# DLRM tower: one explicit event order for all engines, gram evacuation shared between ScalarE and VectorE, and the gram turn split from the pair sums

A Trainium2 kernel in raw Bass, reviewed for correctness before it was run.

## The reference

~~~python
import numpy as np
import jax
import jax.numpy as jnp
def _softmax(x, axis=-1):
    return jax.nn.softmax(x, axis=axis)
def _gelu(x):
    return jax.nn.gelu(x, approximate=True)
def _silu(x):
    return jax.nn.silu(x)
def _sigmoid(x):
    return jax.nn.sigmoid(x)
def _layernorm(x, axis=-1, eps=1e-05):
    m = jnp.mean(x, axis=axis, keepdims=True)
    v = jnp.var(x, axis=axis, keepdims=True)
    return (x - m) / jnp.sqrt(v + eps)
def _scatter_add(tgt, idx, src, axis=0):
    return tgt.at[idx].add(src)
def _segment_sum(src, seg, n):
    return jax.ops.segment_sum(src, seg, n)
kernel_name = 'mk_dlrm_tower_d1_rec_r8_be10d7'
def setup_inputs(seed: int=0):
    np.random.seed(seed)
    _w = jnp.asarray
    def _rec_inputs():
        import jax
        import jax.numpy as jnp
        _tk = jax.random.key(seed)
        ids = jnp.stack([jax.random.randint(jax.random.fold_in(_tk, 200 + f), (2048,), 0, v, jnp.int32) for f, v in enumerate([125000, 1000, 12500, 12500, 12500, 12500, 12500, 12500, 12500, 1250, 12500, 12500, 1000, 1000, 1000, 1250, 1000, 1000, 1000, 1250, 1000, 1250, 1000, 1000, 1000, 1000])], axis=1)
        tbl_0 = 0.05 * jax.random.normal(jax.random.fold_in(_tk, 500 + 0), (125000, 128), jnp.float32)
        tbl_1 = 0.05 * jax.random.normal(jax.random.fold_in(_tk, 500 + 1), (1000, 128), jnp.float32)
        tbl_2 = 0.05 * jax.random.normal(jax.random.fold_in(_tk, 500 + 2), (12500, 128), jnp.float32)
        tbl_3 = 0.05 * jax.random.normal(jax.random.fold_in(_tk, 500 + 3), (12500, 128), jnp.float32)
        tbl_4 = 0.05 * jax.random.normal(jax.random.fold_in(_tk, 500 + 4), (12500, 128), jnp.float32)
        tbl_5 = 0.05 * jax.random.normal(jax.random.fold_in(_tk, 500 + 5), (12500, 128), jnp.float32)
        tbl_6 = 0.05 * jax.random.normal(jax.random.fold_in(_tk, 500 + 6), (12500, 128), jnp.float32)
        tbl_7 = 0.05 * jax.random.normal(jax.random.fold_in(_tk, 500 + 7), (12500, 128), jnp.float32)
        tbl_8 = 0.05 * jax.random.normal(jax.random.fold_in(_tk, 500 + 8), (12500, 128), jnp.float32)
        tbl_9 = 0.05 * jax.random.normal(jax.random.fold_in(_tk, 500 + 9), (1250, 128), jnp.float32)
        tbl_10 = 0.05 * jax.random.normal(jax.random.fold_in(_tk, 500 + 10), (12500, 128), jnp.float32)
        tbl_11 = 0.05 * jax.random.normal(jax.random.fold_in(_tk, 500 + 11), (12500, 128), jnp.float32)
        tbl_12 = 0.05 * jax.random.normal(jax.random.fold_in(_tk, 500 + 12), (1000, 128), jnp.float32)
        tbl_13 = 0.05 * jax.random.normal(jax.random.fold_in(_tk, 500 + 13), (1000, 128), jnp.float32)
        tbl_14 = 0.05 * jax.random.normal(jax.random.fold_in(_tk, 500 + 14), (1000, 128), jnp.float32)
        tbl_15 = 0.05 * jax.random.normal(jax.random.fold_in(_tk, 500 + 15), (1250, 128), jnp.float32)
        tbl_16 = 0.05 * jax.random.normal(jax.random.fold_in(_tk, 500 + 16), (1000, 128), jnp.float32)
        tbl_17 = 0.05 * jax.random.normal(jax.random.fold_in(_tk, 500 + 17), (1000, 128), jnp.float32)
        tbl_18 = 0.05 * jax.random.normal(jax.random.fold_in(_tk, 500 + 18), (1000, 128), jnp.float32)
        tbl_19 = 0.05 * jax.random.normal(jax.random.fold_in(_tk, 500 + 19), (1250, 128), jnp.float32)
        tbl_20 = 0.05 * jax.random.normal(jax.random.fold_in(_tk, 500 + 20), (1000, 128), jnp.float32)
        tbl_21 = 0.05 * jax.random.normal(jax.random.fold_in(_tk, 500 + 21), (1250, 128), jnp.float32)
        tbl_22 = 0.05 * jax.random.normal(jax.random.fold_in(_tk, 500 + 22), (1000, 128), jnp.float32)
        tbl_23 = 0.05 * jax.random.normal(jax.random.fold_in(_tk, 500 + 23), (1000, 128), jnp.float32)
        tbl_24 = 0.05 * jax.random.normal(jax.random.fold_in(_tk, 500 + 24), (1000, 128), jnp.float32)
        tbl_25 = 0.05 * jax.random.normal(jax.random.fold_in(_tk, 500 + 25), (1000, 128), jnp.float32)
        _rk = jax.random.fold_in(_tk, 7)
        r_dense_x = -0.000514642 + 1.00011 * jax.random.normal(jax.random.fold_in(_rk, 101), (2048, 128), jnp.float32)
        W_top1 = 0.0456912 * jax.random.normal(jax.random.fold_in(_tk, 801), (479, 512), jnp.float32)
        W_top2 = 0.0441942 * jax.random.normal(jax.random.fold_in(_tk, 802), (512, 256), jnp.float32)
        W_top3 = 0.0625 * jax.random.normal(jax.random.fold_in(_tk, 803), (256, 1), jnp.float32)
        b_top1 = jnp.zeros((512,), jnp.float32)
        b_top2 = jnp.zeros((256,), jnp.float32)
        return (r_dense_x, ids, tbl_0, tbl_1, tbl_2, tbl_3, tbl_4, tbl_5, tbl_6, tbl_7, tbl_8, tbl_9, tbl_10, tbl_11, tbl_12, tbl_13, tbl_14, tbl_15, tbl_16, tbl_17, tbl_18, tbl_19, tbl_20, tbl_21, tbl_22, tbl_23, tbl_24, tbl_25, W_top1, b_top1, W_top2, b_top2, W_top3)
    r_dense_x, ids, tbl_0, tbl_1, tbl_2, tbl_3, tbl_4, tbl_5, tbl_6, tbl_7, tbl_8, tbl_9, tbl_10, tbl_11, tbl_12, tbl_13, tbl_14, tbl_15, tbl_16, tbl_17, tbl_18, tbl_19, tbl_20, tbl_21, tbl_22, tbl_23, tbl_24, tbl_25, W_top1, b_top1, W_top2, b_top2, W_top3 = _rec_inputs()
    def _L0_rec_setup():
        import jax, jax.numpy as jnp
        import numpy as np
        F = 26
        D = 128
        B = 2048
        _TRIU_I, _TRIU_J = np.triu_indices(F + 1, k=1)
        _TRIU_I = jnp.asarray(_TRIU_I)
        _TRIU_J = jnp.asarray(_TRIU_J)
        key = jax.random.key(seed)
        k1, k2 = jax.random.split(key)
        sparse_x = jax.random.normal(k1, (B, F, D), dtype=jnp.float32)
        dense_x = jax.random.normal(k2, (B, D), dtype=jnp.float32)
        return {'sparse_x': sparse_x, 'dense_x': dense_x}
    _L0_rec_all = _L0_rec_setup()
    _L0_rec_in = {k: v for k, v in _L0_rec_all.items() if k in ()}
    del _L0_rec_all
    return {'r_dense_x': r_dense_x, 'ids': ids, 'tbl_0': tbl_0, 'tbl_1': tbl_1, 'tbl_2': tbl_2, 'tbl_3': tbl_3, 'tbl_4': tbl_4, 'tbl_5': tbl_5, 'tbl_6': tbl_6, 'tbl_7': tbl_7, 'tbl_8': tbl_8, 'tbl_9': tbl_9, 'tbl_10': tbl_10, 'tbl_11': tbl_11, 'tbl_12': tbl_12, 'tbl_13': tbl_13, 'tbl_14': tbl_14, 'tbl_15': tbl_15, 'tbl_16': tbl_16, 'tbl_17': tbl_17, 'tbl_18': tbl_18, 'tbl_19': tbl_19, 'tbl_20': tbl_20, 'tbl_21': tbl_21, 'tbl_22': tbl_22, 'tbl_23': tbl_23, 'tbl_24': tbl_24, 'tbl_25': tbl_25, 'W_top1': W_top1, 'b_top1': b_top1, 'W_top2': W_top2, 'b_top2': b_top2, 'W_top3': W_top3}
def reference(r_dense_x, ids, tbl_0, tbl_1, tbl_2, tbl_3, tbl_4, tbl_5, tbl_6, tbl_7, tbl_8, tbl_9, tbl_10, tbl_11, tbl_12, tbl_13, tbl_14, tbl_15, tbl_16, tbl_17, tbl_18, tbl_19, tbl_20, tbl_21, tbl_22, tbl_23, tbl_24, tbl_25, W_top1, b_top1, W_top2, b_top2, W_top3):
    import jax
    import jax.numpy as jnp
    def _L0_rec_ref(sparse_x, dense_x):
        import jax, jax.numpy as jnp
        import numpy as np
        F = 26
        D = 128
        B = 2048
        _TRIU_I, _TRIU_J = np.triu_indices(F + 1, k=1)
        _TRIU_I = jnp.asarray(_TRIU_I)
        _TRIU_J = jnp.asarray(_TRIU_J)
        combined = jnp.concatenate([sparse_x, dense_x[:, None, :]], axis=1)
        interact = jnp.einsum('bfd,bgd->bfg', combined, combined)
        return interact[:, _TRIU_I, _TRIU_J]
    e = jnp.stack([tbl_0[ids[:, 0]], tbl_1[ids[:, 1]], tbl_2[ids[:, 2]], tbl_3[ids[:, 3]], tbl_4[ids[:, 4]], tbl_5[ids[:, 5]], tbl_6[ids[:, 6]], tbl_7[ids[:, 7]], tbl_8[ids[:, 8]], tbl_9[ids[:, 9]], tbl_10[ids[:, 10]], tbl_11[ids[:, 11]], tbl_12[ids[:, 12]], tbl_13[ids[:, 13]], tbl_14[ids[:, 14]], tbl_15[ids[:, 15]], tbl_16[ids[:, 16]], tbl_17[ids[:, 17]], tbl_18[ids[:, 18]], tbl_19[ids[:, 19]], tbl_20[ids[:, 20]], tbl_21[ids[:, 21]], tbl_22[ids[:, 22]], tbl_23[ids[:, 23]], tbl_24[ids[:, 24]], tbl_25[ids[:, 25]]], axis=1)
    z = _L0_rec_ref(e, r_dense_x)
    z = z.reshape(z.shape[0], -1)
    h = jnp.concatenate([z, r_dense_x], axis=1)
    h = jnp.maximum(h @ W_top1 + b_top1, 0.0)
    h = jnp.maximum(h @ W_top2 + b_top2, 0.0)
    y = h @ W_top3
    return y
_drawn_inputs = setup_inputs
def setup_inputs(seed=0):
    import zlib
    import numpy as np
    out = dict(_drawn_inputs(seed))
    spreads = {'b_top1': (0.0, 0.1), 'b_top2': (0.0, 0.1)}
    factors = {}
    for name, (base, spread) in spreads.items():
        noise = np.random.default_rng([zlib.crc32(name.encode()), seed]).standard_normal(out[name].shape)
        drawn = base * np.exp(spread * noise) if base else spread * noise
        out[name] = jnp.asarray(drawn.astype(out[name].dtype))
    for name, factor in factors.items():
        out[name] = (out[name] * factor).astype(out[name].dtype)
    return out
~~~

## The kernel before

This version passed the check below.

~~~python
from contextlib import ExitStack
import concourse.bass as bass
from concourse import mybir
ALU = mybir.AluOpType
ACT = mybir.ActivationFunctionType
F32 = mybir.dt.float32
F32R = mybir.dt.float32r
I32 = mybir.dt.int32
P = 128
SPARSE = 26
FEATS = SPARSE + 1
FPAD = 32
GSLOTS = FEATS + 1
GCOLS = 2 * GSLOTS - 2
LOW0 = GSLOTS - 1
D = 128
TILE = 128
TPI = 2
NB = TILE * TPI
QUADS = TILE // 4
STEPS = 8
QPS = QUADS // STEPS
GSN = TPI * STEPS
PICKED = [1, 12, 13, 14, 16, 17, 18, 20]
GATHERED = [f for f in range(SPARSE) if f not in PICKED]
NP_, NGA = len(PICKED), len(GATHERED)
SLOTS = GATHERED + [SPARSE] + PICKED
ROWS, CHUNKS = 125, 8
OH_BUFS = 2
HALF = len(PICKED) // 2
T_GROUPS = [range(g, min(g + 4, NGA + 1)) for g in range(0, NGA + 1, 4)]
NT = len(T_GROUPS)
NTURNS = TPI * NT
NGROUPS = NP_ + NTURNS
ORDER = [
    ("pick", 0), ("turn", 0, 0), ("pick", 1), ("turn", 0, 1), ("pick", 2), ("turn", 0, 2), ("pairs", 1),
    ("pick", 3), ("turn", 0, 3), ("pick", 4), ("turn", 0, 4), ("pick", 5), ("turn", 1, 0),
    ("pick", 6), ("turn", 1, 1), ("pick", 7), ("turn", 1, 2), ("layer", 0),
    ("gram", 0, 0), ("gram", 0, 1), ("turn", 1, 3), ("layer", 1), ("gram", 0, 2), ("gram", 0, 3), ("turn", 1, 4), ("layer", 2),
    ("gram", 0, 4), ("gram", 0, 5), ("layer", 3), ("gram", 0, 6), ("gram", 0, 7), ("layer", 4),
    ("gram", 1, 0), ("gram", 1, 1), ("layer", 5), ("gram", 1, 2), ("gram", 1, 3), ("layer", 6),
    ("gram", 1, 4), ("gram", 1, 5), ("pairs", 0), ("gram", 1, 6), ("gram", 1, 7),
]
CONVERT_AT = ("pick", 4)
BANKED = [e for e in ORDER if e[0] in ("pick", "turn")]
TURNS = [e for e in ORDER if e[0] == "turn"]
assert NP_ % 2 == 0 and NGROUPS % 2 == 0 and len(BANKED) == NGROUPS
def steps(first):
    return [e for e in ORDER if not (first and (e[0] == "layer" or e == ("pairs", 1)))]
def group(*what):
    return BANKED.index(what)
def turned(t):
    return group("turn", t, NT - 1) + 1
def pair_blocks():
    return [
        (1, 0, 0, 16, 16, 11),
        (1, 0, 0, 8, 8, 8),
        (1, 0, 16, 8, 24, 3),
        (3, 8, 0, 4, 4, 4),
        (6, 4, 0, 2, 2, 2),
        (1, 0, 24, 2, 26, 1),
        (13, 2, 0, 1, 1, 1),
    ]
def pair_order():
    def row(f, g):
        f, g = sorted((SLOTS[f], SLOTS[g]))
        return f * (FEATS - 1) - f * (f - 1) // 2 + g - f - 1
    return [row(f0 + n * step + r, g0 + n * step + c)
            for blocks, step, f0, rows, g0, cols in pair_blocks()
            for n in range(blocks) for r in range(rows) for c in range(cols)]
NPAIRS = FEATS * (FEATS - 1) // 2
KC = 4
ZPAD = (KC - 1) * P
def dlrm_tower(nc, dense_x, ids, picked_ids, tables, w1_pairs, w1_dense, b1, w2, b2, w3, out):
    B = dense_x.shape[0]
    ITERS = B // NB
    H1 = w1_pairs.shape[1]
    H2 = w2.shape[1]
    O1, O2 = H1 // P, H2 // P
    with ExitStack() as ctx:
        def sb(name, shape, dt=F32):
            return ctx.enter_context(nc.sbuf_tensor(name, shape, dt))
        def sem(name):
            return ctx.enter_context(nc.semaphore(name))
        idx = [sb(f"idx{t}", [P, SPARSE], I32) for t in range(TPI)]
        emb = [sb(f"emb{t}", [P, NGA + 1, D]) for t in range(TPI)]
        HIGH, LOW = 0, 1
        embT = sb("embT", [P, TPI, QUADS, 2, 4, FPAD], F32R)
        table_hi = sb("table_hi", [P, NP_, CHUNKS, D], F32R)
        table_lo = sb("table_lo", [P, NP_, CHUNKS, D], F32R)
        pids = sb("pids", [P, NP_, NB], I32)
        pidf = pids.bitcast(F32)
        onehot = [sb(f"onehot{k}", [P, CHUNKS, NB], F32R) for k in range(OH_BUFS)]
        row_int = sb("row_int", [P, 1], I32)
        row0 = sb("row0", [P, 1])
        dense = [sb(f"dense{t}", [P, D]) for t in range(TPI)]
        grams = sb("grams", [P, 2, GCOLS, FPAD])
        gram = grams[:, 0]
        gramT = grams[:, 1]
        z = sb("z", [P, ZPAD])
        zT = sb("zT", [P, KC, NB])
        h1T = sb("h1T", [P, O1, NB])
        h2T = zT[:, 0:O2, :]
        y_row = h1T[0:1, 0, :]
        w1_sb = sb("w1_sb", [P, KC, H1])
        w2_sb = sb("w2_sb", [P, O1, H2])
        small = sb("small", [P, O2 + O1 + O2])
        w3_sb, b1_sb, b2_sb = small[:, 0:O2], small[:, O2:O2 + O1], small[:, O2 + O1:O2 + O1 + O2]
        ident = sb("ident", [P, P])
        staged = [buf[0:ROWS, at:at + CHUNKS * D] for buf, size in (
            (grams.rearrange("p r x f -> p (r x f)"), 2 * GCOLS * FPAD), (zT.rearrange("p c b -> p (c b)"), KC * NB),
            (h1T.rearrange("p c b -> p (c b)"), O1 * NB), (w1_sb.rearrange("p c n -> p (c n)"), KC * H1),
            (w2_sb.rearrange("p c n -> p (c n)"), O1 * H2))
            for at in range(0, size - CHUNKS * D + 1, CHUNKS * D)][:NP_]
        assert len(staged) == NP_
        group_ps = [ctx.enter_context(nc.psum_tensor(f"group_ps{k}", [P, 512], F32)) for k in range(2)]
        gram_ps = [ctx.enter_context(nc.psum_tensor(f"gram_ps{k}", [P, 2, 512], F32)) for k in range(2)]
        mlp_ps = ctx.enter_context(nc.psum_tensor("mlp_ps", [P, 1024], F32))
        s_weights = sem("s_weights")
        s_zero = sem("s_zero")
        s_zpad = sem("s_zpad")
        s_ident0 = sem("s_ident0")
        s_ident = sem("s_ident")
        s_rows = sem("s_rows")
        s_row0 = sem("s_row0")
        s_staged = [sem(f"s_staged{k}") for k in range(NP_)]
        s_hi = sem("s_hi")
        s_lo = sem("s_lo")
        s_pids = [sem(f"s_pids{h}") for h in range(2)]
        s_pidf = [sem(f"s_pidf{h}") for h in range(2)]
        s_onehot = sem("s_onehot")
        s_ids = [sem(f"s_ids{t}") for t in range(TPI)]
        s_dense = [sem(f"s_dense{t}") for t in range(TPI)]
        s_dense1 = [sem(f"s_dense1{t}") for t in range(TPI)]
        s_gathered = [sem(f"s_gathered{t}") for t in range(TPI)]
        s_gathering = sem("s_gathering")
        s_group = sem("s_group")
        s_out = sem("s_out")
        s_low = sem("s_low")
        s_gram = sem("s_gram")
        s_gout = sem("s_gout")
        s_gramT = sem("s_gramT")
        s_sum = sem("s_sum")
        s_z = sem("s_z")
        s_zt = sem("s_zt")
        s_zT = sem("s_zT")
        s_h1 = sem("s_h1")
        s_h1T = sem("s_h1T")
        s_h2 = sem("s_h2")
        s_h2T = sem("s_h2T")
        s_y = sem("s_y")
        s_yrow = sem("s_yrow")
        s_stored = sem("s_stored")
        ids_t = ids.rearrange("(n p) f -> n p f", p=TILE)
        dense_t = dense_x.rearrange("(n p) d -> n p d", p=TILE)
        out_t = out.rearrange("(n a b) o -> n a (b o)", a=1, b=NB)
        WEIGHT_LOADS = 7
        block = ctx.enter_context(nc.Block())
        @block.sync
        def _(sp):
            def load_ids(i, t):
                sp.dma_start(idx[t][:], ids_t[i * TPI + t]).then_inc(s_ids[t], 16)
            def load_dense(i, t):
                sp.dma_start(emb[t][:, NGA, :], dense_t[i * TPI + t]).then_inc(s_dense[t], 16)
            def load_dense1(i, t):
                sp.dma_start(dense[t][:], dense_t[i * TPI + t]).then_inc(s_dense1[t], 16)
            def load_pids(i, h):
                part = slice(h * HALF, (h + 1) * HALF)
                sp.dma_start(pids[:, part, :], picked_ids[i][part].partition_broadcast(P)).then_inc(s_pids[h], 16)
            def store(i):
                sp.wait_ge(s_yrow, i + 1)
                sp.dma_start(out_t[i], y_row[:]).then_inc(s_stored, 16)
            load_ids(0, 0)
            load_ids(0, 1)
            load_pids(0, 0)
            load_pids(0, 1)
            for k, f in enumerate(PICKED):
                rows = tables[f].rearrange("(p c) d -> p (c d)", c=CHUNKS)
                for p0, p1 in ((0, ROWS // 16 * 16), (ROWS // 16 * 16, ROWS)):
                    sp.dma_start(staged[k][p0:p1, :], rows[p0:p1]).then_inc(s_staged[k], 16)
            load_dense(0, 0)
            load_dense(0, 1)
            sp.wait_ge(s_zero, 2)
            sp.dma_start(w1_sb[:, 0:KC - 2, :],
                         w1_pairs[0:(KC - 2) * P].rearrange("(c p) n -> p c n", p=P)).then_inc(s_weights, 16)
            sp.dma_start(w1_sb[0:NPAIRS - (KC - 2) * P, KC - 2, :], w1_pairs[(KC - 2) * P:NPAIRS]).then_inc(s_weights, 16)
            sp.dma_start(w1_sb[:, KC - 1, :], w1_dense).then_inc(s_weights, 16)
            sp.dma_start(w2_sb[:], w2.rearrange("(c p) n -> p c n", p=P)).then_inc(s_weights, 16)
            with nc.allow_non_contiguous_dma(reason="small vectors"):
                sp.dma_start(w3_sb, w3.rearrange("(c p) n -> p (c n)", p=P)).then_inc(s_weights, 16)
                sp.dma_start(b1_sb, b1.rearrange("(c p) -> p c", p=P)).then_inc(s_weights, 16)
                sp.dma_start(b2_sb, b2.rearrange("(c p) -> p c", p=P)).then_inc(s_weights, 16)
            def alongside(i, first):
                sp.wait_ge(s_gathered[0], i * (16 * NGA) + 16 * NGA)
                load_ids(i + 1, 0)
                if not first:
                    sp.wait_ge(s_zt, i * TPI - 1)
                    load_dense1(i, 0)
                sp.wait_ge(s_onehot, i * NP_ + HALF)
                load_pids(i + 1, 0)
                if not first:
                    sp.wait_ge(s_zt, i * TPI)
                    load_dense1(i, 1)
                sp.wait_ge(s_group, i * NGROUPS + turned(0))
                load_dense(i + 1, 0)
                sp.wait_ge(s_gathered[1], i * (16 * NGA) + 16 * NGA)
                load_ids(i + 1, 1)
                sp.wait_ge(s_onehot, i * NP_ + NP_)
                load_pids(i + 1, 1)
                sp.wait_ge(s_group, i * NGROUPS + turned(1))
                load_dense(i + 1, 1)
                if not first:
                    store(i - 1)
            for t in range(TPI):
                load_dense1(0, t)
            alongside(0, True)
            with sp.Fori(1, ITERS - 1) as i:
                alongside(i, False)
            for t in range(TPI):
                sp.wait_ge(s_zt, (ITERS - 2) * TPI + t + 1)
                load_dense1(ITERS - 1, t)
            store(ITERS - 2)
            store(ITERS - 1)
            sp.wait_ge(s_stored, 16 * ITERS)
        @block.gpsimd
        def _(pool):
            nc.gpsimd.iota(row_int[:], pattern=[[0, 1]], base=0, channel_multiplier=-CHUNKS).then_inc(s_rows, 1)
            nc.gpsimd.memset(ident[:], 0.0).then_inc(s_ident0, 1)
            pool.wait_ge(s_ident0, 1)
            nc.gpsimd.affine_select(out=ident[:], in_=ident[:], compare_op=ALU.not_equal, fill=1.0, base=0,
                                    pattern=[[-1, P]], channel_multiplier=1).then_inc(s_ident, 1)
            def gathers(i, first):
                for t in range(TPI):
                    pool.wait_ge(s_ids[t], i * 16 + 16)
                    if not first:
                        pool.wait_ge(s_group, i * NGROUPS + (turned(t) - NGROUPS))
                    pool.sem_inc(s_gathering, 1)
                    for n, f in enumerate(GATHERED):
                        nc.gpsimd.indirect_dma_start(
                            out=emb[t][:, n, :], out_offset=None, in_=tables[f],
                            in_offset=bass.IndirectOffsetOnAxis(ap=idx[t][:, f:f + 1], axis=0),
                        ).then_inc(s_gathered[t], 16)
            gathers(0, True)
            with pool.Fori(1, ITERS) as i:
                gathers(i, False)
        @block.tensor
        def _(pe):
            pe.wait_ge(s_ident, 1)
            def wait_bank(i, n, first):
                before = BANKED[n - 2]
                if first and n < 2:
                    return
                if before[0] == "turn":
                    pe.wait_ge(s_low, i * NTURNS + (TURNS.index(before) + 1 - (NTURNS if n < 2 else 0)))
                else:
                    pe.wait_ge(s_out, i * NGROUPS + (n - 1))
            def pick(i, k, first):
                n = group("pick", k)
                wait_bank(i, n, first)
                if first:
                    pe.wait_ge(s_lo, k + 1)
                pe.wait_ge(s_onehot, i * NP_ + k + 1)
                for r, part in enumerate((table_hi, table_lo)):
                    for c in range(CHUNKS):
                        mm = pe.matmul(group_ps[n % 2][:, r * NB:(r + 1) * NB], part[0:ROWS, k, c, :],
                                       onehot[k % OH_BUFS][0:ROWS, c, :], start=(c == 0), stop=(c == CHUNKS - 1))
                mm.then_inc(s_group, 1)
            def turn(i, t, g, first):
                n = group("turn", t, g)
                if g == 0:
                    pe.wait_ge(s_gathered[t], i * (16 * NGA) + 16 * NGA)
                    pe.wait_ge(s_dense[t], i * 16 + 16)
                wait_bank(i, n, first)
                for k, f in enumerate(T_GROUPS[g]):
                    mm = pe.transpose(group_ps[n % 2][:, k * P:(k + 1) * P], emb[t][:, f, :], ident[:])
                mm.then_inc(s_group, 1)
            def gram_step(i, t, m, first):
                if m == 0:
                    pe.wait_ge(s_out, i * NGROUPS + max(turned(t), group("pick", NP_ - 1) + 1))
                    pe.wait_ge(s_low, i * NTURNS + TURNS.index(("turn", t, NT - 1)) + 1)
                n = t * STEPS + m
                if not (first and n < 2):
                    pe.wait_ge(s_gout, i * GSN + (n - 1))
                for k in range(QPS):
                    q = m * QPS + k
                    products = gram_ps[n % 2][:, k // 2, (k % 2) * 8 * GSLOTS:(k % 2 + 1) * 8 * GSLOTS]
                    mm = pe.matmul(products.rearrange("p (s r g) -> p r s g", s=4, r=2),
                                   embT[:, t, q, HIGH].rearrange("d s f -> d (s f)"),
                                   embT[:, t, q, :, :, 0:GSLOTS], start=True, stop=True)
                mm.then_inc(s_gram, 1)
            def pairs(i, t):
                pe.wait_ge(s_z, i * TPI + t + 1)
                if t > 0:
                    pe.wait_ge(s_zT, i * TPI + t)
                pe.wait_ge(s_dense1[t], i * 16 + 16)
                for c in range(KC):
                    rows = z[:, c * P:(c + 1) * P] if c < KC - 1 else dense[t][:]
                    mm = pe.transpose(mlp_ps[:, c * P:(c + 1) * P], rows, ident[:])
                mm.then_inc(s_zt, 1)
            def layer1(i, o, first):
                if o == 0:
                    pe.wait_ge(s_zT, i * TPI + TPI)
                elif o == O1 // 2 and not first:
                    pe.wait_ge(s_yrow, i)
                for c in range(KC):
                    mm = pe.matmul(mlp_ps[:, o * NB:(o + 1) * NB], w1_sb[:, c, o * P:(o + 1) * P], zT[:, c, :],
                                   start=(c == 0), stop=(c == KC - 1))
                if o % (O1 // 2) == O1 // 2 - 1:
                    mm.then_inc(s_h1, 1)
            def layer2(i, o):
                if o == 0:
                    pe.wait_ge(s_h1T, i * 2 + 2)
                for c in range(O1):
                    mm = pe.matmul(mlp_ps[:, o * NB:(o + 1) * NB], w2_sb[:, c, o * P:(o + 1) * P], h1T[:, c, :],
                                   start=(c == 0), stop=(c == O1 - 1))
                if o == O2 - 1:
                    mm.then_inc(s_h2, 1)
            def layer3(i):
                pe.wait_ge(s_h2T, i + 1)
                for c in range(O2):
                    mm = pe.matmul(mlp_ps[0:1, 512:512 + NB], w3_sb[:, c:c + 1], h2T[:, c, :],
                                   start=(c == 0), stop=(c == O2 - 1))
                mm.then_inc(s_y, 1)
            def layer(i, part, first):
                if part < O1:
                    layer1(i, part, first)
                elif part < O1 + O2:
                    layer2(i, part - O1)
                else:
                    layer3(i)
            def iteration(i, before, first_mlp=False):
                first = before is None
                for kind, *what in steps(first):
                    if kind == "pick":
                        pick(i, *what, first)
                    elif kind == "turn":
                        turn(i, *what, first)
                    elif kind == "gram":
                        gram_step(i, *what, first)
                    elif kind == "pairs":
                        pairs(i if what == [0] else before, *what)
                    else:
                        layer(before, *what, first_mlp)
            pe.wait_ge(s_zpad, 1)
            iteration(0, None)
            pe.wait_ge(s_weights, 16 * WEIGHT_LOADS)
            iteration(1, 0, True)
            with pe.Fori(2, ITERS) as i:
                iteration(i, i - 1)
            pairs(ITERS - 1, 1)
            for part in range(O1 + O2 + 1):
                layer(ITERS - 1, part, False)
        def gram_view(s, m):
            return gram[32 * s:32 * s + FPAD, :, m * QPS:(m + 1) * QPS].rearrange("f x (h q) -> f h q x", h=2)
        def gram_block(n, s):
            return gram_ps[n % 2][32 * s:32 * s + FPAD, :, 0:16 * GSLOTS].rearrange(
                "f h (q s x) -> f s h q x", s=4, x=2 * GSLOTS)[:, s, :, :, 1:1 + GCOLS]
        def turned_slots(t, g, part):
            slots = T_GROUPS[g]
            return embT[:, t, :, part, :, slots[0]:slots[-1] + 1].rearrange("d q s f -> d f s q")
        def turned_group(t, g):
            k = len(T_GROUPS[g])
            return group_ps[group("turn", t, g) % 2][:, 0:k * P].rearrange("d (f s q) -> d f s q", f=k, s=4)
        @block.scalar
        def _(act):
            def copy(o, x):
                return nc.scalar.activation(o, x, ACT.Copy)
            def convert_ids(i, h):
                act.wait_ge(s_pids[h], i * 16 + 16)
                part = slice(h * HALF, (h + 1) * HALF)
                nc.scalar.activation(pidf[:, part, :], pids[:, part, :], ACT.Identity,
                                     bias=row0[:, 0:1]).then_inc(s_pidf[h], 1)
            act.wait_ge(s_row0, 1)
            convert_ids(0, 0)
            convert_ids(0, 1)
            for k in range(NP_):
                act.wait_ge(s_staged[k], 32)
                copy(table_hi[0:ROWS, k].rearrange("p c d -> p (c d)"), staged[k]).then_inc(s_hi, 1)
            act.wait_ge(s_zero, 2)
            def take_picked(i, k, first):
                n = group("pick", k)
                act.wait_ge(s_group, i * NGROUPS + n + 1)
                if k == 0 and not first:
                    act.wait_ge(s_gram, i * GSN)
                copy(embT.rearrange("d t q r s f -> d r s (t q) f")[:, :, :, :, NGA + 1 + k],
                     group_ps[n % 2].rearrange("d (r s x) -> d r s x", r=2, s=4)).then_inc(s_out, 1)
            def take_turned(i, t, g, first):
                act.wait_ge(s_group, i * NGROUPS + group("turn", t, g) + 1)
                if g == 0 and not first:
                    act.wait_ge(s_gram, i * GSN + (STEPS * (t + 1) - GSN))
                copy(turned_slots(t, g, HIGH), turned_group(t, g)).then_inc(s_out, 1)
            def take_gram(i, t, m, first):
                n = t * STEPS + m
                act.wait_ge(s_gram, i * GSN + n + 1)
                if m == 0 and not (first and t == 0):
                    act.wait_ge(s_gramT, i * TPI + t)
                for s in range(4):
                    last = copy(gram_view(s, m), gram_block(n, s))
                last.then_inc(s_gout, 1)
            def hidden1(i, half, first):
                act.wait_ge(s_h1, i * 2 + half + 1)
                if half == 0 and not first:
                    act.wait_ge(s_stored, i * 16)
                for o in range(half * O1 // 2, (half + 1) * O1 // 2):
                    last = nc.scalar.activation(h1T[:, o, :], mlp_ps[:, o * NB:(o + 1) * NB], ACT.Relu,
                                                bias=b1_sb[:, o:o + 1])
                last.then_inc(s_h1T, 1)
            def hidden2(i):
                act.wait_ge(s_h2, i + 1)
                for o in range(O2):
                    last = nc.scalar.activation(h2T[:, o, :], mlp_ps[:, o * NB:(o + 1) * NB], ACT.Relu,
                                                bias=b2_sb[:, o:o + 1])
                last.then_inc(s_h2T, 1)
            def y_out(i):
                act.wait_ge(s_y, i + 1)
                copy(y_row, mlp_ps[0:1, 512:512 + NB]).then_inc(s_yrow, 1)
            def layer(i, part, first):
                if part in (O1 // 2 - 1, O1 - 1):
                    hidden1(i, part // (O1 // 2), first)
                elif part == O1 + O2 - 1:
                    hidden2(i)
                elif part == O1 + O2:
                    y_out(i)
            def iteration(i, before, first_mlp=False, last=False):
                first = before is None
                if not first:
                    convert_ids(i, 1)
                for kind, *what in steps(first):
                    if kind == "pick":
                        take_picked(i, *what, first)
                    elif kind == "turn":
                        take_turned(i, *what, first)
                    elif kind == "gram":
                        take_gram(i, *what, first)
                    elif kind == "layer":
                        layer(before, *what, first_mlp)
                    if (kind, *what) == CONVERT_AT and not last:
                        convert_ids(i + 1, 0)
            iteration(0, None)
            act.wait_ge(s_weights, 16 * WEIGHT_LOADS)
            iteration(1, 0, True)
            with act.Fori(2, ITERS - 1) as i:
                iteration(i, i - 1)
            iteration(ITERS - 1, ITERS - 2, last=True)
            for part in range(O1 + O2 + 1):
                layer(ITERS - 1, part, False)
        def pair_view(column0, f_in_rows, blocks, step, f0, rows, g0, cols):
            c0, r0 = (g0, f0) if f_in_rows else (f0, g0)
            nc_, nr = (cols, rows) if f_in_rows else (rows, cols)
            at = (column0 + c0) * FPAD + r0
            flat = gramT.rearrange("p x f -> p (x f)")
            if blocks == 1:
                v = gramT[:, column0 + c0:column0 + c0 + nc_, r0:r0 + nr].rearrange("p (n x) f -> p n x f", n=1)
            else:
                size = step * (FPAD + 1)
                whole = flat[:, at:at + (blocks - 1) * size]
                v = bass.AP(tensor=whole.tensor, offset=whole.offset,
                            ap=[list(whole.ap[0]), [size, blocks], [FPAD, nc_], [1, nr]])
            return v.rearrange("p n x f -> p n f x") if f_in_rows else v
        @block.vector
        def _(dve):
            copy = nc.vector.tensor_copy
            dve.wait_ge(s_rows, 1)
            copy(row0[:], row_int[:]).then_inc(s_row0, 1)
            nc.vector.memset(z[:, NPAIRS:ZPAD], 0.0).then_inc(s_zpad, 1)
            def one_hot(i, k, first):
                if k % HALF == 0:
                    dve.wait_ge(s_pidf[k // HALF], i + 1)
                if not (first and k < OH_BUFS):
                    n = group("pick", k - OH_BUFS) if k >= OH_BUFS else group("pick", k - OH_BUFS + NP_) - NGROUPS
                    dve.wait_ge(s_group, i * NGROUPS + (n + 1))
                for c in range(CHUNKS):
                    last = nc.vector.tensor_scalar(onehot[k % OH_BUFS][0:ROWS, c, :], pidf[0:ROWS, k, :],
                                                   float(c), None, ALU.is_equal)
                last.then_inc(s_onehot, 1)
            for k in range(OH_BUFS):
                one_hot(0, k, True)
            for k in range(NP_):
                dve.wait_ge(s_hi, k + 1)
                nc.vector.tensor_tensor(table_lo[0:ROWS, k].rearrange("p c d -> p (c d)"), staged[k],
                                        table_hi[0:ROWS, k].rearrange("p c d -> p (c d)"),
                                        ALU.subtract).then_inc(s_lo, 1)
            dve.wait_ge(s_zpad, 1)
            zeros = z[:, NPAIRS:NPAIRS + FPAD - FEATS]
            zeros = bass.AP(tensor=zeros.tensor, offset=zeros.offset, ap=[
                list(zeros.ap[0]), [0, TPI * QUADS * 2 * 4], [1, FPAD - FEATS]])
            copy(embT.rearrange("d t q r s f -> d (t q r s) f")[:, :, FEATS:FPAD], zeros).then_inc(s_zero, 1)
            dve.wait_ge(s_lo, NP_)
            nc.vector.memset(w1_sb[64:P, KC - 2, :], 0.0).then_inc(s_zero, 1)
            def low_part(i, t, g):
                n = group("turn", t, g)
                dve.wait_ge(s_out, i * NGROUPS + n + 1)
                nc.vector.tensor_tensor(turned_slots(t, g, LOW), turned_group(t, g), turned_slots(t, g, HIGH),
                                        ALU.subtract).then_inc(s_low, 1)
            def compress(i, t, first):
                dve.wait_ge(s_gout, i * GSN + STEPS * (t + 1))
                if not (first and t == 0):
                    dve.wait_ge(s_z, i * TPI + t)
                nc.vector.transpose(gramT.rearrange("p x f -> p (x f)"),
                                    gram.rearrange("p x q -> p (x q)")).then_inc(s_gramT, 1)
                dve.wait_ge(s_gramT, i * TPI + t + 1)
                if not (first and t == 0):
                    dve.wait_ge(s_zt, i * TPI + t)
                for term in range(2):
                    at = 0
                    for blocks, step, f0, rows, g0, cols in pair_blocks():
                        n = blocks * rows * cols
                        pair = z[:, at:at + n].rearrange("p (n r c) -> p n r c", n=blocks, r=rows)
                        rectangle = (blocks, step, f0, rows, g0, cols)
                        if term == 0:
                            last = nc.vector.tensor_tensor(pair, pair_view(-1, True, *rectangle),
                                                           pair_view(LOW0, True, *rectangle), ALU.add)
                        else:
                            last = nc.vector.tensor_tensor(pair, pair, pair_view(LOW0, False, *rectangle), ALU.add)
                        at += n
                    if term == 0:
                        last.then_inc(s_sum, 1)
                        dve.wait_ge(s_sum, i * TPI + t + 1)
                last.then_inc(s_z, 1)
            def pairs_out(i, t, first):
                dve.wait_ge(s_zt, i * TPI + t + 1)
                if t == 0 and not first:
                    dve.wait_ge(s_y, i)
                copy(zT[:, :, t * TILE:(t + 1) * TILE],
                     mlp_ps[:, 0:KC * P].rearrange("p (c b) -> p c b", c=KC)).then_inc(s_zT, 1)
            def iteration(i, before, last=False):
                first = before is None
                for kind, *what in steps(first):
                    if kind == "pick":
                        k = what[0] + OH_BUFS
                        if k < NP_:
                            one_hot(i, k, first)
                        elif not last:
                            one_hot(i + 1, k - NP_, False)
                    elif kind == "turn":
                        low_part(i, *what)
                    elif kind == "pairs":
                        pairs_out(i if what == [0] else before, *what, first)
                    elif kind == "gram" and what[1] == STEPS - 1:
                        compress(i, what[0], first)
            iteration(0, None)
            with dve.Fori(1, ITERS - 1) as i:
                iteration(i, i - 1)
            iteration(ITERS - 1, ITERS - 2, last=True)
            pairs_out(ITERS - 1, 1, False)
def kernel(**inputs):
    import numpy as np
    import concourse.bacc as bacc
    from concourse.bass_utils import run_bass_kernel_spmd
    nc = bacc.Bacc("TRN2", target_bir_lowering=False, num_devices=1)
    w1 = np.asarray(inputs["W_top1"])
    arrays = {
        "dense_x": inputs["r_dense_x"], "ids": inputs["ids"],
        "picked_ids": np.asarray(inputs["ids"]).reshape(-1, TPI, 4, QUADS, SPARSE)[..., PICKED].transpose(
            0, 4, 2, 1, 3).reshape(-1, NP_, NB),
        **{f"tbl_{f}": inputs[f"tbl_{f}"] for f in range(SPARSE)},
        "w1_pairs": w1[np.array(pair_order())], "w1_dense": w1[NPAIRS:],
        "b1": inputs["b_top1"], "w2": inputs["W_top2"], "b2": inputs["b_top2"], "w3": inputs["W_top3"],
    }
    arrays = {k: np.ascontiguousarray(v) for k, v in arrays.items()}
    ap = {k: nc.dram_tensor(k, v.shape, mybir.dt.from_np(v.dtype), kind="ExternalInput").ap()
          for k, v in arrays.items()}
    out = nc.dram_tensor("y", (arrays["ids"].shape[0], 1), F32, kind="ExternalOutput").ap()
    dlrm_tower(nc, ap["dense_x"], ap["ids"], ap["picked_ids"], [ap[f"tbl_{f}"] for f in range(SPARSE)],
               ap["w1_pairs"], ap["w1_dense"], ap["b1"], ap["w2"], ap["b2"], ap["w3"], out)
    r = run_bass_kernel_spmd(nc, [arrays], core_ids=[0])
    return r.results[0]["y"]
~~~

## The change

The change takes load off ScalarE by letting VectorE evacuate part of each gram product: two of the four 32-partition blocks in tile 0 and one in tile 1, counted on a new semaphore `s_gout_dve`. One-hot building, id conversion and the pair additions become named events in `ORDER`, so each engine's place for them is explicit. The gram turn (`turn_gram`) is separated from the additions (`add_terms`), so PE can go on with the next grams while VectorE sums. The MLP layers of the previous iteration are spread over the whole iteration, with the last one at its end.

~~~diff
--- before.py
+++ after.py
@@ -32,22 +32,24 @@
 NT = len(T_GROUPS)
 NTURNS = TPI * NT
 NGROUPS = NP_ + NTURNS
 ORDER = [
-    ("pick", 0), ("turn", 0, 0), ("pick", 1), ("turn", 0, 1), ("pick", 2), ("turn", 0, 2), ("pairs", 1),
-    ("pick", 3), ("turn", 0, 3), ("pick", 4), ("turn", 0, 4), ("pick", 5), ("turn", 1, 0),
-    ("pick", 6), ("turn", 1, 1), ("pick", 7), ("turn", 1, 2), ("layer", 0),
-    ("gram", 0, 0), ("gram", 0, 1), ("turn", 1, 3), ("layer", 1), ("gram", 0, 2), ("gram", 0, 3), ("turn", 1, 4), ("layer", 2),
-    ("gram", 0, 4), ("gram", 0, 5), ("layer", 3), ("gram", 0, 6), ("gram", 0, 7), ("layer", 4),
-    ("gram", 1, 0), ("gram", 1, 1), ("layer", 5), ("gram", 1, 2), ("gram", 1, 3), ("layer", 6),
-    ("gram", 1, 4), ("gram", 1, 5), ("pairs", 0), ("gram", 1, 6), ("gram", 1, 7),
+    ("pick", 0), ("ids", 1), ("onehot", 2), ("turn", 0, 0), ("pick", 1), ("add", 1), ("onehot", 3), ("turn", 0, 1),
+    ("pick", 2), ("onehot", 4), ("turn", 0, 2), ("pick", 3), ("onehot", 5), ("turn", 0, 3), ("pairs", 1),
+    ("pick", 4), ("onehot", 6), ("turn", 0, 4), ("layer", 0), ("pick", 5), ("onehot", 7), ("turn", 1, 0),
+    ("pick", 6), ("onehot", 0), ("turn", 1, 1), ("ids", 0), ("pick", 7), ("onehot", 1), ("turn", 1, 2),
+    ("gram", 0, 0), ("gram", 0, 1), ("turn", 1, 3), ("layer", 1), ("gram", 0, 2), ("gram", 0, 3), ("turn", 1, 4),
+    ("gram", 0, 4), ("gram", 0, 5), ("layer", 2), ("gram", 0, 6), ("gram", 0, 7), ("layer", 3),
+    ("gram", 1, 0), ("gram", 1, 1), ("layer", 4), ("add", 0), ("gram", 1, 2), ("gram", 1, 3), ("layer", 5),
+    ("gram", 1, 4), ("gram", 1, 5), ("pairs", 0), ("gram", 1, 6), ("gram", 1, 7), ("layer", 6),
 ]
-CONVERT_AT = ("pick", 4)
+GRAM_SHARES = [2] * STEPS + [1] * STEPS
+NSHARES = sum(map(bool, GRAM_SHARES))
 BANKED = [e for e in ORDER if e[0] in ("pick", "turn")]
 TURNS = [e for e in ORDER if e[0] == "turn"]
 assert NP_ % 2 == 0 and NGROUPS % 2 == 0 and len(BANKED) == NGROUPS
 def steps(first):
-    return [e for e in ORDER if not (first and (e[0] == "layer" or e == ("pairs", 1)))]
+    return [e for e in ORDER if not (first and (e[0] == "layer" or e in (("pairs", 1), ("add", 1), ("ids", 1))))]
 def group(*what):
     return BANKED.index(what)
 def turned(t):
     return group("turn", t, NT - 1) + 1
@@ -138,8 +140,9 @@
         s_out = sem("s_out")
         s_low = sem("s_low")
         s_gram = sem("s_gram")
         s_gout = sem("s_gout")
+        s_gout_dve = sem("s_gout_dve")
         s_gramT = sem("s_gramT")
         s_sum = sem("s_sum")
         s_z = sem("s_z")
         s_zt = sem("s_zt")
@@ -280,8 +283,10 @@
                     pe.wait_ge(s_low, i * NTURNS + TURNS.index(("turn", t, NT - 1)) + 1)
                 n = t * STEPS + m
                 if not (first and n < 2):
                     pe.wait_ge(s_gout, i * GSN + (n - 1))
+                    if GRAM_SHARES[(n - 2) % GSN]:
+                        pe.wait_ge(s_gout_dve, i * NSHARES + (sum(map(bool, GRAM_SHARES[:(n - 2) % GSN + 1])) - (NSHARES if n < 2 else 0)))
                 for k in range(QPS):
                     q = m * QPS + k
                     products = gram_ps[n % 2][:, k // 2, (k % 2) * 8 * GSLOTS:(k % 2 + 1) * 8 * GSLOTS]
                     mm = pe.matmul(products.rearrange("p (s r g) -> p r s g", s=4, r=2),
@@ -338,9 +343,9 @@
                     elif kind == "gram":
                         gram_step(i, *what, first)
                     elif kind == "pairs":
                         pairs(i if what == [0] else before, *what)
-                    else:
+                    elif kind == "layer":
                         layer(before, *what, first_mlp)
             pe.wait_ge(s_zpad, 1)
             iteration(0, None)
             pe.wait_ge(s_weights, 16 * WEIGHT_LOADS)
@@ -393,9 +398,9 @@
                 n = t * STEPS + m
                 act.wait_ge(s_gram, i * GSN + n + 1)
                 if m == 0 and not (first and t == 0):
                     act.wait_ge(s_gramT, i * TPI + t)
-                for s in range(4):
+                for s in range(4 - GRAM_SHARES[n]):
                     last = copy(gram_view(s, m), gram_block(n, s))
                 last.then_inc(s_gout, 1)
             def hidden1(i, half, first):
                 act.wait_ge(s_h1, i * 2 + half + 1)
@@ -422,10 +427,8 @@
                 elif part == O1 + O2:
                     y_out(i)
             def iteration(i, before, first_mlp=False, last=False):
                 first = before is None
-                if not first:
-                    convert_ids(i, 1)
                 for kind, *what in steps(first):
                     if kind == "pick":
                         take_picked(i, *what, first)
                     elif kind == "turn":
@@ -433,9 +436,11 @@
                     elif kind == "gram":
                         take_gram(i, *what, first)
                     elif kind == "layer":
                         layer(before, *what, first_mlp)
-                    if (kind, *what) == CONVERT_AT and not last:
+                    elif kind == "ids" and what == [1]:
+                        convert_ids(i, 1)
+                    elif kind == "ids" and not last:
                         convert_ids(i + 1, 0)
             iteration(0, None)
             act.wait_ge(s_weights, 16 * WEIGHT_LOADS)
             iteration(1, 0, True)
@@ -491,14 +496,22 @@
                 n = group("turn", t, g)
                 dve.wait_ge(s_out, i * NGROUPS + n + 1)
                 nc.vector.tensor_tensor(turned_slots(t, g, LOW), turned_group(t, g), turned_slots(t, g, HIGH),
                                         ALU.subtract).then_inc(s_low, 1)
-            def compress(i, t, first):
+            def take_gram_share(i, t, m):
+                n = t * STEPS + m
+                dve.wait_ge(s_gram, i * GSN + n + 1)
+                for s in range(4 - GRAM_SHARES[n], 4):
+                    last = copy(gram_view(s, m), gram_block(n, s))
+                last.then_inc(s_gout_dve, 1)
+            def turn_gram(i, t, first):
                 dve.wait_ge(s_gout, i * GSN + STEPS * (t + 1))
+                dve.wait_ge(s_gout_dve, i * NSHARES + sum(map(bool, GRAM_SHARES[:STEPS * (t + 1)])))
                 if not (first and t == 0):
                     dve.wait_ge(s_z, i * TPI + t)
                 nc.vector.transpose(gramT.rearrange("p x f -> p (x f)"),
                                     gram.rearrange("p x q -> p (x q)")).then_inc(s_gramT, 1)
+            def add_terms(i, t, first):
                 dve.wait_ge(s_gramT, i * TPI + t + 1)
                 if not (first and t == 0):
                     dve.wait_ge(s_zt, i * TPI + t)
                 for term in range(2):
@@ -525,24 +538,30 @@
                      mlp_ps[:, 0:KC * P].rearrange("p (c b) -> p c b", c=KC)).then_inc(s_zT, 1)
             def iteration(i, before, last=False):
                 first = before is None
                 for kind, *what in steps(first):
-                    if kind == "pick":
-                        k = what[0] + OH_BUFS
-                        if k < NP_:
-                            one_hot(i, k, first)
+                    if kind == "onehot":
+                        if what[0] >= OH_BUFS:
+                            one_hot(i, *what, first)
                         elif not last:
-                            one_hot(i + 1, k - NP_, False)
+                            one_hot(i + 1, *what, False)
                     elif kind == "turn":
                         low_part(i, *what)
                     elif kind == "pairs":
                         pairs_out(i if what == [0] else before, *what, first)
-                    elif kind == "gram" and what[1] == STEPS - 1:
-                        compress(i, what[0], first)
+                    elif kind == "gram":
+                        t, m = what
+                        if GRAM_SHARES[t * STEPS + m]:
+                            take_gram_share(i, t, m)
+                        if m == STEPS - 1:
+                            turn_gram(i, t, first)
+                    elif kind == "add":
+                        add_terms(i if what == [0] else before, *what, first)
             iteration(0, None)
             with dve.Fori(1, ITERS - 1) as i:
                 iteration(i, i - 1)
             iteration(ITERS - 1, ITERS - 2, last=True)
+            add_terms(ITERS - 1, 1, False)
             pairs_out(ITERS - 1, 1, False)
 def kernel(**inputs):
     import numpy as np
     import concourse.bacc as bacc
~~~

## The check

The check is the build for the chip, then a run in the instruction-level simulator with its race detector on. The run must end, and the outputs must be finite and agree with the reference within bounds. The ways it can end:

A. it passes
B. a data race: two accesses to the same memory (SBUF, PSUM or DRAM) that nothing orders, a PSUM bank conflict among them
C. a semaphore race: a wait that different increments can meet, or an increment or clear that is not ordered with a wait and can change what the wait sees
D. deadlock or hang: instructions wait on each other for ever, whether the build finds the cycle, the simulator stops, or the run times out
E. NaN or inf turns up in an output or on the way
F. wrong values: finite, but they differ from the reference by more than the check allows
G. a read of memory that was never written or still holds another tile's data, or an access out of bounds
H. the build refuses the kernel: no space, an operand or instruction that the hardware rules do not allow, or a check of the builder such as low-precision accumulation
I. the chip stops the program with an error

## The review, before the run

**Group banks.** `BANKED` comes out identical to before: pick0, turn00, pick1 … pick7, turn12, turn13, turn14, 18 entries. The waits in `wait_bank` therefore keep their meaning. Safe.

**One-hot events.**
- `("onehot", 0)` follows pick 6 and waits for `s_group` 18i+13, which is pick 6. `("onehot", 1)` waits for pick 7. `("onehot", k)` for k≥2 follows pick k-2 and precedes pick k.
- `convert_ids(i + 1, 0)` runs on ScalarE after turn 1 1. That turn needs only `low_part(1, 0)`, which VectorE issues before blocking on `s_pidf[0]`. No cycle.
- `pids` half 0 is reloaded after `s_onehot` 8i+4 and half 1 after 8i+8. Safe.

**`s_gout_dve`.**
- All 16 shares are nonzero, so NSHARES is 16.
- For n=0 PE waits for 16i-1, for n=1 16i, and for n≥2 16i+n-1. Each is exactly the share two steps back.
- `turn_gram` waits for 16i+8 and 16i+16. Counts are right.

**Gram tiles.** ScalarE and VectorE read the same `gram_ps` banks together, but at different `32 * s` blocks. The Trainium skill's PSUM page says different quadrants of one bank do not collide. The writes into `gram` are disjoint in partitions.

One weaker point is here. `take_gram_share(i, 1, 0)` overwrites `gram` after the transpose in `turn_gram(i, 0)`, with only VectorE program order between them. ScalarE has `act.wait_ge(s_gramT, ...)` for the same hazard. Elsewhere VectorE waits on its own semaphore before overwriting something it has read, as in `dve.wait_ge(s_lo, NP_)`.

**z and gramT.** `add_terms(before, 1)` waits for `s_zt` 2·before+1, and `turn_gram` waits for `s_z` 2i+t. Both are met in order.

**zT aliased by h2T.** Pairs 0 now precedes layer 6. `pairs_out(i, 0)` overwrites `zT`, but it has `dve.wait_ge(s_y, i)`, so layer3 of the previous iteration has read `h2T`. PE reaches layer 6 without needing VectorE past this wait: gram (1,6) and (1,7) need only shares 12 and 13, both issued earlier. No deadlock.

**mlp_ps columns 0..511.** This is the place that deserves the least trust.
- Layers 4 and 5 write these columns (`mlp_ps[:, o * NB:(o + 1) * NB]`, o = 0, 1), and ScalarE reads them in `hidden2`.
- `pairs(i, 0)` then writes the same bank with `pe.transpose(mlp_ps[:, c * P:(c + 1) * P], ...)`, c = 0..3.
- In the old order layer 6 stood before pairs 0. Its `pe.wait_ge(s_h2T, i + 1)` made PE wait until `hidden2` had finished. Pairs 0 itself never had such a wait.
- In the new order layer 6 comes after pairs 0, so that protection is gone.

The remaining waits on PE before `pairs(i, 0)` can be checked one by one:
- Gram (1,5), n=13, waits for `s_gout` 16i+12, which is ScalarE finishing gram (1,3).
- ScalarE's order is gram (1,3), `hidden2`, gram (1,4). Only 16i+13 would cover `hidden2`, and the first wait for that value is in gram (1,6), after pairs 0.
- `s_gout_dve` 16i+12 is VectorE's share of gram (1,3).
- `s_z` 2i+1 comes from `("add", 0)`, which VectorE runs before gram (1,2) and without waiting on `s_h2T`.
- `s_dense1[0]` is an old DMA. The `s_zT` wait applies only for t > 0.

So nothing orders the PE transposes after the ScalarE reads. This first occurs in iteration 1, with `hidden2(0)` against `pairs(1, 0)`.

The window is real. When ScalarE finishes gram (1,3) it starts two 256-column activations, roughly 0.36 µs each by the skill's PSUM-source cycle formula. PE, released by the same increment, has four 224-column matmuls and then the transposes. This is a PSUM write against a read on the same bank and quadrants. If the timing went wrong undetected, h2 would be wrong.

**Other checks.**
- Layer3 uses bank 1, and `y_out` is guarded by `s_yrow`.
- Stores and `s_stored` counts hold through i = 7.
- The tail adds `add_terms(ITERS - 1, 1, False)` before `pairs_out`.
- Operand shapes for the VectorE copies match those ScalarE already used.
- Numerics are unchanged.

Chances: A 6%, B 86%, C 1%, D 2%, E 0.5%, F 3%, G 0.5%, H 0.5%, I 0.5%.
Forecast: B

## The result

The version failed with a data race.

~~~text
RaceCondition: Single-core race (core 0)
WRITE(grams) without proper synchronization with prior op READ(grams) which is DVE instruction #119, but this WRITE is only synchronized with DVE instructions through #118.
Prior Instruction I-2320 : DVE StreamTranspose wait:S[s_gout_dve]>=8 out=[dt.float32@grams_set+1728:[[3456, 128], [1, 1728]]] in=[dt.float32@grams_set:[[3456, 128], [1, 1728]]]  update:S[s_gramT]++1
Current Instruction I-2322 : DVE TensorCopy wait:S[s_gram]>=9 out=[dt.float32@grams_set+331776:[[3456, 32], [1, 4], [32, 54]]] in=[dt.float32@gram_ps0_set+98473:[[1024, 32], [512, 2], [224, 2], [1, 54]]]  update:S[s_gout_dve]++1
~~~

## The repair

A later version passed the same check. Against the failing version:

~~~diff
--- before.py
+++ after.py
@@ -40,7 +40,7 @@
     ("gram", 0, 0), ("gram", 0, 1), ("turn", 1, 3), ("layer", 1), ("gram", 0, 2), ("gram", 0, 3), ("turn", 1, 4),
     ("gram", 0, 4), ("gram", 0, 5), ("layer", 2), ("gram", 0, 6), ("gram", 0, 7), ("layer", 3),
     ("gram", 1, 0), ("gram", 1, 1), ("layer", 4), ("add", 0), ("gram", 1, 2), ("gram", 1, 3), ("layer", 5),
-    ("gram", 1, 4), ("gram", 1, 5), ("pairs", 0), ("gram", 1, 6), ("gram", 1, 7), ("layer", 6),
+    ("gram", 1, 4), ("gram", 1, 5), ("layer", 6), ("gram", 1, 6), ("gram", 1, 7), ("pairs", 0),
 ]
 GRAM_SHARES = [2] * STEPS + [1] * STEPS
 NSHARES = sum(map(bool, GRAM_SHARES))
@@ -497,9 +497,11 @@
                 dve.wait_ge(s_out, i * NGROUPS + n + 1)
                 nc.vector.tensor_tensor(turned_slots(t, g, LOW), turned_group(t, g), turned_slots(t, g, HIGH),
                                         ALU.subtract).then_inc(s_low, 1)
-            def take_gram_share(i, t, m):
+            def take_gram_share(i, t, m, first):
                 n = t * STEPS + m
                 dve.wait_ge(s_gram, i * GSN + n + 1)
+                if m == 0 and not (first and t == 0):
+                    dve.wait_ge(s_gramT, i * TPI + t)
                 for s in range(4 - GRAM_SHARES[n], 4):
                     last = copy(gram_view(s, m), gram_block(n, s))
                 last.then_inc(s_gout_dve, 1)
@@ -551,7 +553,7 @@
                     elif kind == "gram":
                         t, m = what
                         if GRAM_SHARES[t * STEPS + m]:
-                            take_gram_share(i, t, m)
+                            take_gram_share(i, t, m, first)
                         if m == STEPS - 1:
                             turn_gram(i, t, first)
                     elif kind == "add":
~~~

## Which parts matter

Each of these was run through the same check:

- only the part of the repair at lines 43 to 43 (from `("gram", 1, 4), ("gram", 1, 5), ("pairs", 0), ("gram", 1, 6), ("gram",`) of the failing version: failed with a data race, as before
- the repair without its part at lines 43 to 43 (from `("gram", 1, 4), ("gram", 1, 5), ("pairs", 0), ("gram", 1, 6), ("gram",`) of the failing version: failed with a data race ("PsumBankConflict: PSUM bank conflict (core 0): Activation READ(mlp_ps) and the earlier PE WRITE(mlp_ps) both use PSUM bank 6, partitions 0-31, and nothing orders them: the earlier instruction is PE instruction #488 and engine Activation is only synchronized with PE instructions through #476. Two engines may not access one 2048-byte PSUM bank within the same 32-partition quadrant at the same time, reads included and whether or not their bytes overlap (here partitions 0-127 on PE and 0-127 on Activation): the bank is one single-ported RAM per partition and")

## Why

The version holds two independent races. The tool printed the one that occurs first.

**The printed race is on `gram`, within VectorE.**
- `turn_gram(i, 0)` transposes all of `gram` into `gramT` and increments `s_gramT`.
- The next VectorE event is `("gram", 1, 0)`. There `take_gram_share(i, 1, 0)` waits only for `dve.wait_ge(s_gram, i * GSN + n + 1)` and copies into `gram`.
- The wait on `s_gramT` now sits in `add_terms`, and `("add", 0)` comes after `("gram", 1, 1)`. Only VectorE program order separates the transpose's read from the copy's write.

The message fits by count:
- `wait:S[s_gout_dve]>=8` is tile 0 of iteration 0, and `S[s_gram]>=9` is n = 8, that is gram (1, 0).
- The output offset 331776 is 96 · 3456, so partition 96, block s = 3, the single share of tile 1.
- VectorE issues 28 instructions before iteration 0 (2 set-up, 16 one-hot, 8 low tables, 2 zero fills). Then come 64 one-hots, 10 low parts and 16 share copies, 118 in all, so the transpose is #119.
- The transpose's own wait covers VectorE through #118. The copy's wait adds nothing that covers #119.

The version before was safe because VectorE never wrote `gram`, and ScalarE waits on `s_gramT` at m = 0. The change added a second writer without that wait and moved VectorE's own wait later.

**The second race is on `mlp_ps` columns 0..511.** The new `ORDER` puts `("pairs", 0)` before `("layer", 6)`. In the old order layer 6's wait on `s_h2T` kept the PE transposes of pairs 0 behind `hidden2`'s reads. So did gram (1, 4)'s wait for `s_gout` 16i+11, because ScalarE then ran `hidden2` before it took gram (1, 2). The new order also moves layer 5 after gram (1, 3), so neither protection is left.

The run without the line 43 part shows this race as a bank conflict on bank 6. With one instruction per PE call, numbered from 1, iteration 0 has 234 instructions (128 pick, 38 turn, 64 gram, 4 pairs). Iteration 1 has 242 through layer 5, which ends at #476, the increment `hidden2` waits on. Gram (1, 4), gram (1, 5) and pairs 0 add 4 each, so #488 is the last transpose of pairs 0.

**What the repair does.**
- `if m == 0 and not (first and t == 0): dve.wait_ge(s_gramT, i * TPI + t)` makes the copy wait for the transpose's completion. This cures the printed race with a real order, and in-order issue then covers the later shares of the tile. The `first` parameter and the changed call only carry the flag.
- The line 43 part puts layer 6 before pairs 0 again, so PE waits for `s_h2T` before it overwrites bank 6. This cures the second race.
- The runs of parts decide that both are needed. Line 43 alone fails as before, and the rest alone fails on `mlp_ps`.

By the code, the t = 0 case of the new wait is already met: in every iteration after the first, `("add", 1)` waits for `s_gramT` at 2i before gram (0, 0). For the second race either half of the line 43 part looks enough by the code: layer 6 before pairs 0, or pairs 0 after gram (1, 6), whose wait for `s_gout` 16i+13 comes after `hidden2` in ScalarE's order. None of these reduced forms was run.

The evidence does not show whether either race would have changed the output values.

## On a chip

For the printed pair the evidence does not show harm. The Trainium skill's VectorE page measures stale data without a semaphore for reads after writes, not for a write after a read, and its model of held instructions would hold this copy until the transpose has finished, because it writes from quadrant 3 where the transpose's output starts in quadrant 0. The `mlp_ps` race would do harm if the accesses overlapped: the skill's PSUM page reports that a PE write against a ScalarE read on one bank and quadrant raises `PSUM_COLLISION` and mostly returns wrong data to the reader.

## The review in hindsight

The letter was right, and both races are in the review with their lines. The step that carried the forecast was the walk through every PE wait before `pairs(i, 0)`, ending in "nothing orders the PE transposes after the ScalarE reads". The run without the line 43 part confirms it.

The ranking was wrong. The race the tool reported was called only "One weaker point", although the review stated its cause exactly: "with only VectorE program order between them". It stopped short of a conclusion there. Its own example, `dve.wait_ge(s_lo, NP_)` before the memset of `w1_sb`, is the same write after a same-engine read, and it shows that there the kernel does not rely on program order for that hazard.

The code also settles which race comes first. `steps(first)` drops all layers in iteration 0, and the review itself places the `mlp_ps` race first in iteration 1. The transpose and the share copy already meet in iteration 0. Carried to the end, that comparison would have named the `gram` write as the first failure.

## What to carry to other kernels

When a second engine takes over part of a buffer's writes, give it every wait the first writer had, including the wait for the reader, even where that reader runs on the same engine. When a helper is split and its halves are moved apart, list what each internal wait was protecting and check that it still stands before the next write. When events are reordered, look for waits that protected a neighbour by position only, as layer 6's `s_h2T` wait and the grams' `s_gout` waits protected pairs 0. After the first race is found, keep looking: here removing either one alone still left a failing kernel.
